# A change to a kernel

A Trainium2 kernel in Tile for eight cores. Each change is traced through the code before it is run; then its result is given, and at the end why.

## The inputs

From the reference program:

~~~python
kernel_name = 'mk_prb_d1_jaxref_r8_c470a9'
~~~

The reference program's inputs, by name, type and shape, before any split over the cores:

~~~text
L0_attn_x: bfloat16 [16, 512, 128]
L0_attn_Wq: bfloat16 [128, 1024]
L0_attn_Wk: bfloat16 [128, 1024]
L0_attn_Wv: bfloat16 [128, 1024]
L0_attn_Wo: bfloat16 [1024, 128]
L0_attn_bo: bfloat16 [128]
L0_attn_rel_pos_bias: bfloat16 [16, 128]
L0_ffn_wqkv: bfloat16 [2, 128, 1536]
L0_ffn_q_scale: bfloat16 [2, 64]
L0_ffn_k_scale: bfloat16 [2, 64]
L0_ffn_wo: bfloat16 [2, 512, 128]
L0_ffn_ln_g: bfloat16 [2, 128]
L0_ffn_ln_b: bfloat16 [2, 128]
L0_ffn_w1: bfloat16 [2, 128, 682]
L0_ffn_b1: bfloat16 [2, 682]
L0_ffn_w2: bfloat16 [2, 341, 128]
L0_ffn_b2: bfloat16 [2, 128]
~~~

## The kernel

This version passes the check below.

~~~python
import numpy as np
import ml_dtypes
from concourse import mybir
import concourse.bass as bass
from concourse.libnrt import PhysicalAddress, get_dma_mask_from_physical, logical_to_physical_core_id
A = mybir.AluOpType
AF = mybir.ActivationFunctionType
BF = mybir.dt.bfloat16
F32 = mybir.dt.float32
NEG = -30000.0
def input_shard_spec():
    return {"L0_attn_x": (("core_a", "core_b", "hbm"), None, None)}
def _consts():
    c = {}
    c["ident"] = np.eye(128)
    c["center"] = np.eye(128) - 1.0 / 128
    c["mean"] = np.full((128, 128), 1.0 / 128)
    r = np.arange(128)[:, None] - 64
    q = np.arange(64)[None, :]
    ok = (r <= q) & (q <= r + 64)
    m = np.where(ok, 0.0, NEG)
    m0 = np.where(ok & (r >= 0), 0.0, NEG)
    c["mask"] = np.concatenate([m0] + [m] * 7, axis=1)
    sel = np.zeros((128, 4, 128))
    for j in range(4):
        for p in range(128):
            for o in range(128):
                if o // 8 == j * 4 + p // 32:
                    sel[p, j, o] = 1.0
    c["sel"] = sel.reshape(128, 512)
    n, dh = 512, 64
    half_idx = np.arange(0, dh, 2, dtype=np.float32)
    inv_freq = (1.0 / 10000.0 ** (half_idx / dh)).astype(np.float32)
    t = np.arange(n, dtype=np.float32)
    fr = t[:, None] * inv_freq[None, :]
    base = (half_idx + 0.4 * dh) / (1.4 * dh)
    power = (t - n // 2) / 32.0
    sc = base[None, :] ** power[:, None]
    cos, sin = np.cos(fr), np.sin(fr)
    for nm, a in (("cq", cos * sc), ("sq", sin * sc), ("ck", cos / sc), ("sk", sin / sc)):
        c[nm] = np.tile(a.T, (4, 1))
    offs, parts, o = {}, [], 0
    for k, v in c.items():
        offs[k] = (o, v.shape[1])
        parts.append(v)
        o += v.shape[1]
    return offs, np.concatenate(parts, axis=1).astype(ml_dtypes.bfloat16)
def kernel(tc, ins, outs):
    nc = tc.nc
    out = outs[0]
    x = ins["L0_attn_x"]
    offs, cnp = _consts()
    cdram = nc.inline_tensor(cnp, name="kconst")
    NC = cnp.shape[1]
    SMALL = offs["cq"][0]
    from contextlib import ExitStack
    with ExitStack() as es:
        cp = es.enter_context(tc.sbuf_pool(name="const", bufs=1))
        wp = es.enter_context(tc.sbuf_pool(name="work", bufs=2))
        pS = es.enter_context(tc.psum_pool(name="psS", bufs=2))
        pF = es.enter_context(tc.psum_pool(name="psF", bufs=2))
        def stile(shape=(128, 2, 512), dt=F32):
            return pS.tile([*shape], dt, name="s", tag="s")
        def ftile(shape=(128, 2, 512), dt=F32):
            return pF.tile([*shape], dt, name="f", tag="f")
        def nosync(frm, to):
            tc.add_manual_dep(frm, to.name, mybir.DependencyInfo(mybir.DependencyClass.NoSync, mybir.DependencyReason.DATA), reason="table order")
        def act(*a, **k):
            i = nc.scalar.activation(*a, **k)
            ins = getattr(i, "ins", i)
            return ins
        pes = ExitStack()
        pp = pes.enter_context(tc.sbuf_pool(name="pro", bufs=1))
        nc.scalar.preload_act_table_set("natural_log_exp_and_others")
        xt = pp.tile([128, 8, 128], BF, name="xt")
        nc.sync.dma_start(out=xt[:].rearrange("p (b m) c -> p b m c", b=2), in_=x[:, :, :].rearrange("b (p m) c -> p b m c", m=4))
        cs = cp.tile([128, SMALL], BF, name="cs")
        ct = pp.tile([128, NC - SMALL], BF, name="ct")
        nc.scalar.dma_start(out=cs[:, :SMALL], in_=cdram[:, :SMALL])
        def C(k):
            o, n = offs[k]
            return cs[:, o:o + n] if o < SMALL else ct[:, o - SMALL:o - SMALL + n]
        wraw = []
        wvf = []
        for l in range(2):
            wraw.append(pp.tile([128, 1024], BF, name=f"wraw{l}"))
            wvf.append(cp.tile([128, 512], BF, name=f"wvf{l}"))
        wq = cp.tile([128, 1024], BF, name="wq")
        wk = cp.tile([128, 1024], BF, name="wk")
        wv = cp.tile([128, 1024], BF, name="wv")
        nc.sync.dma_start(out=wraw[0][:], in_=ins["L0_ffn_wqkv"][0, :, 0:1024])
        nc.scalar.dma_start(out=wv[:], in_=ins["L0_attn_Wv"][:, :])
        nc.sync.dma_start(out=wvf[0][:], in_=ins["L0_ffn_wqkv"][0, :, 1024:1536])
        nc.scalar.dma_start(out=wq[:], in_=ins["L0_attn_Wq"][:, :])
        nc.sync.dma_start(out=wk[:], in_=ins["L0_attn_Wk"][:, :])
        nc.sync.dma_start(out=ct[:], in_=cdram[:, SMALL:])
        rows = pp.tile([32, 128], BF, name="rows")
        nc.vector.memset(rows[:], 0.0)
        relb = cp.tile([16, 128], BF, name="relb")
        for ti, nm in enumerate(("L0_ffn_q_scale", "L0_ffn_k_scale")):
            src = ins[nm][:, :].rearrange("l (f d) -> (l f) d", f=2).unsqueeze(1).to_broadcast([4, 4, 32])
            nc.sync.dma_start(out=rows[ti * 4:ti * 4 + 4, :].rearrange("r (h d) -> r h d", h=4), in_=src)
        nc.sync.dma_start(out=rows[8:10, :], in_=ins["L0_ffn_ln_g"][:, :])
        nc.sync.dma_start(out=rows[10:12, :], in_=ins["L0_ffn_ln_b"][:, :])
        nc.sync.dma_start(out=rows[12:14, :], in_=ins["L0_ffn_b2"][:, :])
        b1v = ins["L0_ffn_b1"][:, :].rearrange("l (a j) -> (l a) j", a=2)
        for k, n in enumerate((128, 128, 85)):
            nc.sync.dma_start(out=rows[14 + k * 4:18 + k * 4, 0:n], in_=b1v[:, k * 128:k * 128 + n])
        nc.sync.dma_start(out=relb[:], in_=ins["L0_attn_rel_pos_bias"][:, :])
        nc.sync.dma_start(out=wraw[1][:], in_=ins["L0_ffn_wqkv"][1, :, 0:1024])
        nc.sync.dma_start(out=wvf[1][:], in_=ins["L0_ffn_wqkv"][1, :, 1024:1536])
        w1a = pp.tile([128, 2, 682], BF, name="w1a")
        nc.sync.dma_start(out=w1a[:], in_=ins["L0_ffn_w1"][:, :, :].rearrange("l p c -> p l c"))
        w1s = [w1a[:, 0], w1a[:, 1]]
        wo2, w2s = [], []
        for l in range(2):
            t = cp.tile([128, 4, 128], BF, name=f"wo2{l}")
            nc.sync.dma_start(out=t[:], in_=ins["L0_ffn_wo"][l, :, :].rearrange("(k p) c -> p k c", p=128))
            wo2.append(t)
            t = cp.tile([128, 3, 128], BF, name=f"w2{l}")
            nc.sync.dma_start(out=t[:, 0:2, :], in_=ins["L0_ffn_w2"][l, 0:256, :].rearrange("(k p) c -> p k c", p=128))
            nc.sync.dma_start(out=t[:85, 2, :], in_=ins["L0_ffn_w2"][l, 256:341, :])
            w2s.append(t)
        wo = cp.tile([128, 8, 128], BF, name="wo")
        nc.sync.dma_start(out=wo[:], in_=ins["L0_attn_Wo"][:, :].rearrange("(k p) c -> p k c", p=128))
        bob = cp.tile([128, 2, 128], BF, name="bob")
        nc.sync.dma_start(out=bob[:, 0, :], in_=ins["L0_attn_bo"][:].partition_broadcast(128))
        nc.sync.dma_start(out=bob[:, 1, :], in_=ins["L0_ffn_b2"][1, :].partition_broadcast(128))
        gath = [nc.dram_tensor(f"gath{b}", [8, 128, 512], BF) for b in range(2)]
        zt = cp.tile([128, 64], BF, name="zt")
        nc.gpsimd.memset(zt[:], 0.0)
        def zero_gath(b, after):
            i = nc.sync.dma_start(out=gath[b][:, :, :].flatten().rearrange("(q k f) -> q k f", q=128, f=64), in_=zt[:].unsqueeze(1).to_broadcast([128, 64, 64]))
            nosync(getattr(i, "ins", i), getattr(after, "ins", after))
        ident = C("ident")
        eps5 = cp.tile([128, 1], F32, name="eps5")
        nc.vector.memset(eps5[:], 1e-5)
        eps30 = cp.tile([128, 1], F32, name="eps30")
        nc.vector.memset(eps30[:], 1e-30)
        st = cp.tile([128, 8, 6], F32, name="st")
        mv = cp.tile([128, 8, 2], F32, name="mv")
        for t in range(8):
            nc.vector.bn_stats(out=st[:, t, :], in_=xt[:, t, :])
        for t in range(8):
            nc.vector.bn_aggr(out=mv[:, t, :], in_=st[:, t, :])
        lv = cp.tile([128, 8], F32, name="lv")
        rs = cp.tile([128, 8], F32, name="rs")
        act(lv[:], mv[:, :, 1], AF.Ln, bias=eps5[:, 0:1])
        act(rs[:], lv[:], AF.Exp, scale=-0.5)
        xn = pp.tile([128, 8, 128], BF, name="xn")
        for t in range(8):
            nc.vector.tensor_scalar(out=xn[:, t, :], in0=xt[:, t, :], scalar1=mv[:, t, 0:1], scalar2=rs[:, t:t + 1],
                                    op0=A.subtract, op1=A.mult)
        xnT = cp.tile([128, 1024], BF, name="xnT")
        hT0 = cp.tile([128, 2, 512], BF, name="hT")
        hT = [hT0, hT0]
        nc.gpsimd.memset(hT0[64:128, :, 0:1], 0.0)
        xnp = ftile([128, 1024], BF)
        for t in range(8):
            nc.tensor.transpose(xnp[:, t * 128:(t + 1) * 128], xn[:, t, :], ident)
        nc.vector.tensor_copy(xnT[:].rearrange("c (b p m) -> c b p m", b=2, m=4), xnp[:].rearrange("c (b m p) -> c b p m", b=2, m=4))
        def shift_into(dst, src, b, eng):
            eng.tensor_copy(dst[0:64, b, :], src[0:64, b * 512:(b + 1) * 512])
            eng.tensor_copy(dst[64:128, b, 1:512], src[64:128, b * 512:b * 512 + 511])
        shift_into(hT[0], xnT, 0, nc.vector)
        shift_into(hT[0], xnT, 1, nc.vector)
        cvp = stile([128, 32], BF)
        nc.tensor.transpose(cvp[:], rows[:], ident[0:32, 0:32])
        cv = cp.tile([128, 32], F32, name="cv")
        nc.vector.tensor_copy(cv[:], cvp[:])
        ncv = cp.tile([128, 8], F32, name="ncv")
        nc.vector.tensor_scalar(out=ncv[:], in0=cv[:, 0:8], scalar1=-1.0, scalar2=None, op0=A.mult)
        lnbb = cp.tile([128, 2], BF, name="lnbb")
        nc.vector.tensor_copy(lnbb[:], cv[:, 10:12])
        lngf = cv[:, 8:10]
        b2f = cv[:, 12:14]
        wqk = []
        tabs = []
        w1p = []
        b1p = []
        for l in range(2):
            t = cp.tile([128, 2, 2, 2, 128], BF, name=f"wqk{l}")
            for ty in range(2):
                for g in range(2):
                    nc.gpsimd.tensor_copy(
                        t[:, ty, g].rearrange("p f (h d) -> p f h d", h=4),
                        wraw[l][:, ty * 512 + g * 256:ty * 512 + g * 256 + 256].rearrange("p (h f d) -> p f h d", h=4, f=2))
            wqk.append(t)
            tt = cp.tile([128, 2, 2, 2, 512], BF, name=f"tab{l}")
            for ty, (cn, sn) in enumerate((("cq", "sq"), ("ck", "sk"))):
                nc.vector.tensor_scalar(out=tt[:, ty, 0, 0, :], in0=C(cn), scalar1=cv[:, ty * 4 + l * 2:ty * 4 + l * 2 + 1], scalar2=None, op0=A.mult)
                nc.vector.tensor_scalar(out=tt[:, ty, 0, 1, :], in0=C(cn), scalar1=cv[:, ty * 4 + l * 2 + 1:ty * 4 + l * 2 + 2], scalar2=None, op0=A.mult)
                nc.vector.tensor_scalar(out=tt[:, ty, 1, 0, :], in0=C(sn), scalar1=ncv[:, ty * 4 + l * 2 + 1:ty * 4 + l * 2 + 2], scalar2=None, op0=A.mult)
                nc.vector.tensor_scalar(out=tt[:, ty, 1, 1, :], in0=C(sn), scalar1=cv[:, ty * 4 + l * 2:ty * 4 + l * 2 + 1], scalar2=None, op0=A.mult)
            tabs.append(tt)
        HB = [(0, 128), (128, 128), (256, 85)]
        for l in range(2):
            bp = stile([128, 6])
            nc.vector.memset(bp[:], 0.0)
            for ag in range(2):
                for k, (o, n) in enumerate(HB):
                    nc.tensor.matmul(bp[:n, ag * 3 + k:ag * 3 + k + 1], w1s[l][:, ag * 341 + o:ag * 341 + o + n],
                                     lnbb[:, l:l + 1], start=True, stop=True)
            bb = cp.tile([128, 6], F32, name=f"b1p{l}")
            nc.vector.tensor_tensor(out=bb[:].rearrange("p (a k) -> p a k", a=2), in0=bp[:].rearrange("p (a k) -> p a k", a=2), in1=cv[:, 14:26].rearrange("p (k l a) -> p l a k", k=3, l=2)[:, l], op=A.add)
            b1p.append(bb)
            t = cp.tile([128, 682], BF, name=f"w1p{l}")
            nc.vector.tensor_scalar(out=t[:], in0=w1s[l], scalar1=lngf[:, l:l + 1], scalar2=None, op0=A.mult)
            w1p.append(t)
        xb = cp.tile([128, 8, 128], F32, name="xb")
        nc.gpsimd.tensor_tensor(out=bob[:, 0, :], in0=bob[:, 0, :], in1=bob[:, 1, :], op=A.add)
        nc.gpsimd.tensor_tensor(out=xb[:], in0=xt[:], in1=bob[:, 0:1, :].to_broadcast([128, 8, 128]), op=A.add)
        nb0 = cp.tile([16, 1], F32, name="nb0")
        nc.vector.tensor_scalar(out=nb0[:], in0=relb[:, 0:1], scalar1=-1.0 / 64, scalar2=None, op0=A.mult)
        erow = cp.tile([16, 384], BF, name="erow")
        nc.vector.memset(erow[:, 0:128], 1.0)
        nc.vector.memset(erow[:, 256:384], 0.0)
        act(erow[:, 128:256], relb[:], AF.Exp, scale=1.0 / 64, bias=nb0[:, 0:1])
        escr = nc.dram_tensor("escr", [16, 384], BF)
        nc.sync.dma_start(out=escr[:, :], in_=erow[:])
        EB = cp.tile([128, 16, 256], BF, name="EB")
        hank = bass.AP(tensor=escr, offset=0, ap=[[1, 128], [384, 16], [1, 256]])
        nc.sync.dma_start(out=EB[:], in_=hank)
        KP = [cp.tile([128, 2, 2, 576], BF, name=f"KP{b}") for b in range(2)]
        QP = [cp.tile([128, 2, 2, 512], BF, name=f"QP{b}") for b in range(2)]
        VO = [cp.tile([128, 4, 8, 65], BF, name=f"VO{b}") for b in range(2)]
        VE = [cp.tile([128, 4, 8, 65], BF, name=f"VE{b}") for b in range(2)]
        VA = cp.tile([128, 8, 16, 65], BF, name="VA")
        for b in range(2):
            nc.gpsimd.memset(KP[b][:, :, :, 0:64], 0.0)
            nc.gpsimd.memset(VO[b][:, :, :, 64:65], 1.0)
            nc.gpsimd.memset(VE[b][0:64, 0, :, :], 0.0)
        nc.gpsimd.memset(VA[:, :, :, 64:65], 1.0)
        pes.close()
        cp2 = es.enter_context(tc.sbuf_pool(name="const2", bufs=1, reuse_waits="tile"))
        x1 = cp2.tile([128, 1024], BF, name="x1T")
        x1T = [x1, x1]
        x2T = [cp2.tile([128, 1024], BF, name="x2T")]
        gT2 = cp.tile([128, 3, 2, 512], BF, name="gT")
        OT0 = cp2.tile([128, 8, 512], BF, name="OTA")
        OTA = [OT0, OT0]
        def normalize(o, dst, tag):
            rc = wp.tile([128, 2, 4, 1], F32, name=tag, bufs=3)
            nc.vector.reciprocal(rc[:], o[:, :, :, 64:65])
            nc.vector.tensor_tensor(out=dst.rearrange("p m (h d) -> p h m d", h=2), in0=o[:, :, :, 0:64],
                                    in1=rc[:].to_broadcast([128, 2, 4, 64]), op=A.mult)
        def oview(t):
            return t[:, :, 0:260].rearrange("p h (m d) -> p h m d", m=4)
        rnd = {}
        def ffn_qkv(l, b):
            h = hT0[:, b, :]
            XS = {}
            SQS = {}
            for ty in range(2):
                for g in range(2):
                    X = wp.tile([128, 2, 512], BF, name="X", bufs=5)
                    SQ = wp.tile([128, 2, 512], BF, name="SQ", bufs=3)
                    XS[ty, g] = X
                    SQS[ty, g] = SQ
                    p = ftile()
                    for f in range(2):
                        nc.tensor.matmul(p[:, f, :], wqk[l][:, ty, g, f, :], h, start=True, stop=True)
                    act(X[:], p[:], AF.Copy)
                    nc.vector.tensor_tensor(out=SQ[:], in0=X[:], in1=X[:], op=A.mult)
                    yield
            for mm in range(2):
                p = ftile()
                for m in range(2):
                    nc.tensor.matmul(p[:, m, :], h[:, (mm * 2 + m) * 128:(mm * 2 + m + 1) * 128], wvf[l][:], start=True, stop=True)
                act(VO[b][:, mm * 2:mm * 2 + 2, :, 0:64], p[:].rearrange("p m (h d) -> p m h d", h=8), AF.Copy)
                yield
            pn = ftile()[:, 0, :]
            i = 0
            for ty in range(2):
                for g in range(2):
                    for f in range(2):
                        nc.tensor.matmul(pn, C("sel")[:, (ty * 2 + g) * 128:(ty * 2 + g + 1) * 128], SQS[ty, g][:, f, :],
                                         start=(i == 0), stop=(i == 7))
                        i += 1
            nc.sync.dma_start(out=VE[b][64:128, :], in_=VO[b][0:64, :])
            nc.sync.dma_start(out=VE[b][0:64, 1:4], in_=VO[b][64:128, 0:3])
            yield
            ln = wp.tile([128, 512], F32, name="ln", bufs=1)
            act(ln[:], pn, AF.Ln, bias=eps30[:, 0:1])
            rn = wp.tile([128, 512], BF, name="rn", bufs=2)
            act(rn[:], ln[:], AF.Exp, scale=-0.5)
            nc.vector.tensor_scalar(out=rn[:], in0=rn[:], scalar1=1e12, scalar2=None, op0=A.min)
            RN = wp.tile([128, 4, 512], BF, name="RN", bufs=2)
            for j in range(4):
                rnd[l, b] = nc.sync.dma_start(out=RN[:, j, :], in_=rn[j * 32:j * 32 + 32:8, :].unsqueeze(1).to_broadcast([4, 32, 512]))
            for g in range(2):
                for ty in range(2):
                    Xv = XS[ty, g][:]
                    XH = XS[ty, g]
                    nc.vector.tensor_tensor(out=XH[:], in0=Xv, in1=RN[:, ty * 2 + g:ty * 2 + g + 1, :].to_broadcast([128, 2, 512]), op=A.mult)
                    m1 = wp.tile([128, 2, 512], BF, name="m1", bufs=1)
                    m2 = wp.tile([128, 2, 512], BF, name="m2", bufs=1)
                    nc.vector.tensor_tensor(out=m1[:], in0=XH[:], in1=tabs[l][:, ty, 0], op=A.mult)
                    nc.vector.tensor_tensor(out=m2[:], in0=XH[:, ::-1, :], in1=tabs[l][:, ty, 1], op=A.mult)
                    dst = QP[b][:, g] if ty == 0 else KP[b][:, g, :, 64:576]
                    (nc.gpsimd if g else nc.vector).tensor_tensor(out=dst, in0=m1[:], in1=m2[:], op=A.add)
        def ffn_attn(l, b):
            O = wp.tile([128, 4, 512], BF, name="Of", bufs=2)
            Pj = {}
            def sim(g, hp):
                S = ftile()
                for h in range(2):
                    nc.tensor.matmul(S[:, h, :], ident, C("mask"), start=True, stop=False)
                for w in range(8):
                    for f in range(2):
                        for hh in range(2):
                            h = hp * 2 + hh
                            nc.tensor.matmul(S[:, hh, w * 64:w * 64 + 64],
                                             KP[b][32 * h:32 * h + 32, g, f, w * 64:w * 64 + 128],
                                             QP[b][32 * h:32 * h + 32, g, f, w * 64:w * 64 + 64],
                                             start=False, stop=(f == 1 and w == 7), tile_position=(32 * h, 0))
                P = wp.tile([128, 2, 512], BF, name="Pf", bufs=3)
                act(P[:], S[:], AF.Exp, scale=8.0)
                Pj[g, hp] = P
            def pv(g, hp):
                P = Pj.pop((g, hp))
                o = oview(ftile())
                for hh in range(2):
                    hd = g * 4 + hp * 2 + hh
                    for w in range(8):
                        V = VE[b] if w % 2 == 0 else VO[b]
                        nc.tensor.matmul(o[(w % 2) * 64:(w % 2) * 64 + 64, hh, w // 2, :], P[:, hh, w * 64:w * 64 + 64],
                                         V[:, w // 2, hd, :], start=True, stop=True)
                normalize(o, O[:, :, (g * 4 + hp * 2) * 64:(g * 4 + hp * 2 + 2) * 64], "rcf")
            js = [(g, hp) for g in range(2) for hp in range(2)]
            sim(*js[0])
            yield
            for i in range(1, 4):
                sim(*js[i])
                yield
                pv(*js[i - 1])
                yield
            pv(*js[3])
            yield
            yield from ffn_o(l, b, O)
        def ffn_o(l, b, O):
            OT = O
            tp = ftile([128, 4, 512], BF)
            for k in range(4):
                for m in range(4):
                    nc.tensor.transpose(tp[:, k, m * 128:(m + 1) * 128], O[:, m, k * 128:(k + 1) * 128], ident)
            nc.vector.tensor_copy(OT[:, 0:2, :], tp[:, 0:2, :])
            act(OT[:, 2:4, :], tp[:, 2:4, :], AF.Copy)
            yield
            y = ftile()[:, 0, :]
            for k in range(4):
                nc.tensor.matmul(y, wo2[l][:, k, :], OT[:, k, :], start=(k == 0), stop=(k == 3))
            res = xnT if l == 0 else x2T[0]
            nc.vector.tensor_tensor(out=x1[:, b * 512:(b + 1) * 512], in0=y, in1=res[:, b * 512:(b + 1) * 512], op=A.add)
            shift_into(h20, x1, b, nc.vector)
            yield
        h20 = cp.tile([128, 2, 512], BF, name="h2")
        nc.gpsimd.memset(h20[64:128, :, 0:1], 0.0)
        hns = cp.tile([128, 2, 512], BF, name="hns")
        def ffn_ln(l, b):
            hv = ftile()
            hc, va = hv[:, 0, :], hv[:, 1, :]
            nc.tensor.matmul(hc, C("center"), h20[:, b, :], start=True, stop=True)
            sq = wp.tile([128, 512], BF, name="lsq", bufs=1)
            act(sq[:], hc, AF.Square)
            nc.tensor.matmul(va, C("mean"), sq[:], start=True, stop=True)
            ln = wp.tile([128, 512], F32, name="ln", bufs=1)
            act(ln[:], va, AF.Ln, bias=eps5[:, 0:1])
            rstd = wp.tile([128, 512], BF, name="rstd", bufs=1)
            act(rstd[:], ln[:], AF.Exp, scale=-0.5)
            nc.vector.tensor_tensor(out=hns[:, b, :], in0=hc, in1=rstd[:], op=A.mult)
            yield
        def ffn_mlp(l, b):
            T1 = ftile()
            T2 = ftile()
            pgs = [T1[:, 0, :], T1[:, 1, :], T2[:, 0, :]]
            for k, (o, n) in enumerate(HB):
                mm = nc.tensor.matmul(pgs[k][:n, :], w1p[l][:, 341 + o:341 + o + n], hns[:, b, :], start=True, stop=True)
            for k, (o, n) in enumerate(HB):
                pg = pgs[k]
                gi = act(gT2[:n, k, b, :], pg[:n, :], AF.Gelu, bias=b1p[l][:n, 3 + k:4 + k])
                if k == 0:
                    nosync(gi, getattr(mm, "ins", mm))
                else:
                    nosync(gi, gp)
                gp = gi
            t = nc.scalar.preload_act_table_set("natural_log_exp_and_others")
            t = getattr(t, "ins", t)
            nosync(t, gi)
            yield
            T3 = ftile()
            pas = [T2[:, 1, :], T3[:, 0, :], T3[:, 1, :]]
            for k, (o, n) in enumerate(HB):
                pa = pas[k]
                nc.tensor.matmul(pa[:n, :], w1p[l][:, o:o + n], hns[:, b, :], start=True, stop=True)
                nc.vector.scalar_tensor_tensor(out=gT2[:n, k, b, :], in0=pa[:n, :], scalar=b1p[l][:n, k:k + 1], in1=gT2[:n, k, b, :],
                                               op0=A.add, op1=A.mult)
            yield
            if l == 0:
                y = ftile()[:, 0, :]
                for k, (o, n) in enumerate(HB):
                    nc.tensor.matmul(y, w2s[l][:n, k, :], gT2[:n, k, b, :], start=(k == 0), stop=(k == 2))
                nc.vector.scalar_tensor_tensor(out=x2T[0][:, b * 512:(b + 1) * 512], in0=y, scalar=b2f[:, l:l + 1],
                                               in1=x1[:, b * 512:(b + 1) * 512], op0=A.add, op1=A.add)
                shift_into(hT0, x2T[0], b, nc.vector)
                yield
        def attn_v(t):
            p = stile()
            for hf in range(2):
                nc.tensor.matmul(p[:, hf, :], xnT[:, t * 128:(t + 1) * 128], wv[:, hf * 512:(hf + 1) * 512], start=True, stop=True)
            act(VA[:, t, :, 0:64], p[:].rearrange("p f (h d) -> p (f h) d", h=8), AF.Copy)
        Ps = {}
        QKs = {}
        def attn_qk(b, pr):
            QK = wp.tile([128, 2, 512], BF, name="QK", bufs=2)
            QKs[b, pr] = QK
            p = stile()
            for i, w in enumerate((wq, wk)):
                nc.tensor.matmul(p[:, i, :], w[:, pr * 128:(pr + 1) * 128], xnT[:, b * 512:(b + 1) * 512], start=True, stop=True)
                if i:
                    act(QK[:, i, :], p[:, i, :], AF.Copy)
                else:
                    nc.vector.tensor_copy(QK[:, i, :], p[:, i, :])
        SEGS = [[(0, 512, 0)], [(1, 384, 0), (3, 128, 384)], [(2, 256, 0)]]
        def attn_s(b, pr, i):
            QK = QKs[b, pr]
            if i == 0:
                Ps[b, pr] = wp.tile([128, 2, 3, 512], BF, name="Pa", bufs=3)
            P = Ps[b, pr]
            S = stile()
            tot = 0
            for kb, n, o in SEGS[i]:
                tot += n
                for h in range(2):
                    nc.tensor.matmul(S[:, h, o:o + n], QK[64 * h:64 * h + 64, 1, kb * 128:(kb + 1) * 128],
                                     QK[64 * h:64 * h + 64, 0, kb * 128:kb * 128 + n], start=True, stop=True)
            act(P[:, :, i, 0:tot], S[:, :, 0:tot], AF.Exp, scale=1.0 / 64)
            if i == 1:
                nc.vector.tensor_tensor(out=P[:, :, 1, 384:512], in0=P[:, :, 1, 384:512], in1=EB[:, pr * 2:pr * 2 + 2, 255:127:-1], op=A.mult)
            if i == 2:
                eb = EB[:, pr * 2:pr * 2 + 2, ::-1]
                nc.gpsimd.tensor_tensor(out=P[:, :, :, 0:256], in0=P[:, :, :, 0:256],
                                        in1=eb.unsqueeze(2).to_broadcast([128, 2, 3, 256]), op=A.mult)
        OAs = {}
        def attn_pv(b, pr):
            P = Ps.pop((b, pr))
            OA = wp.tile([128, 4, 128], BF, name="OA", bufs=2)
            OAs[b, pr] = OA
            o = oview(stile())
            for h in range(2):
                hd = pr * 2 + h
                for qt in range(4):
                    for kb in range(qt + 1):
                        if kb < 3:
                            lt = P[:, h, kb, (qt - kb) * 128:(qt - kb + 1) * 128]
                        else:
                            lt = P[:, h, 1, 384:512]
                        nc.tensor.matmul(o[:, h, qt, :], lt, VA[:, b * 4 + kb, hd, :], start=(kb == 0), stop=(kb == qt))
            normalize(o, OA[:], "rca")
        def attn_tp(b, pr):
            OA = OAs.pop((b, pr))
            tp = stile([128, 512], BF)
            for m in range(4):
                nc.tensor.transpose(tp[:, m * 128:(m + 1) * 128], OA[:, m, :], ident)
            nc.vector.tensor_copy(OT0[:, pr, :], tp[:])
        ot = [cp.tile([128, 512], BF, name=f"outt{b}") for b in range(2)]
        def attn_out(b):
            y = stile([128, 4, 128])
            for m in range(4):
                for k in range(8):
                    nc.tensor.matmul(y[:, m, :], OT0[:, k, m::4], wo[:, k, :], start=(k == 0), stop=(k == 7))
            nc.vector.tensor_tensor(out=xb[:, b * 4:b * 4 + 4, :], in0=y[:], in1=xb[:, b * 4:b * 4 + 4, :], op=A.add)
        def final(b):
            y = ftile([128, 4, 128])
            for m in range(4):
                ops = [(gT2[:n, k, b, m::4], w2s[1][:n, k, :]) for k, (o, n) in enumerate(HB)]
                ops += [(x1[:, b * 512 + m:(b + 1) * 512:4], ident)]
                for i, (l_, r_) in enumerate(ops):
                    nc.tensor.matmul(y[:, m, :], l_, r_, start=(i == 0), stop=(i == len(ops) - 1))
            nc.vector.tensor_tensor(out=ot[b][:].rearrange("p (m c) -> p m c", m=4), in0=y[:], in1=xb[:, b * 4:b * 4 + 4, :], op=A.add)
        pairs = [(b, pr) for b in range(2) for pr in range(8)]
        outdone = [False, False]
        def attn_units():
            attn_qk(*pairs[0])
            yield
            for t in range(4):
                attn_v(t)
                yield
            for i in range(16 + 2):
                if i + 1 < 16:
                    attn_qk(*pairs[i + 1])
                    yield
                if i < 16:
                    attn_s(*pairs[i], 0)
                    yield
                    attn_s(*pairs[i], 1)
                    yield
                if i >= 2:
                    attn_pv(*pairs[i - 2])
                    yield
                if i < 16:
                    attn_s(*pairs[i], 2)
                    yield
                if i >= 2:
                    b, pr = pairs[i - 2]
                    attn_tp(b, pr)
                    yield
                    if pr == 7:
                        attn_out(b)
                        outdone[b] = True
                        yield
                if 2 <= i < 6:
                    attn_v(4 + i - 2)
                    yield
        def ffn_units(b):
            for l in range(2):
                yield from ffn_qkv(l, b)
                yield from ffn_attn(l, b)
                yield from ffn_ln(l, b)
                yield from ffn_mlp(l, b)
        outv = out[:, :, :].rearrange("(r b) t c -> b r (t c)", b=2)
        def gather(cc, b):
            for arm in tc.SwitchCoreId([mybir.EngineType.Pool], n=512):
                node = arm.node_id_4
                phys = [logical_to_physical_core_id(arm.logical - arm.logical % 8 + r, node, trn_type="TRN2") for r in range(8)]
                rank = arm.logical % 8
                to = PhysicalAddress.from_phys(phys[0], node_id=node)
                cc.remote_dma(gath[b][rank, :, :], ot[b][:], remote_sem=cc.sems[b], pid=to.pnc, routing_id=to.rid,
                              dma_engine_mask=get_dma_mask_from_physical(phys[rank], phys[0]))
                if rank == 0:
                    tot = sum(bin(get_dma_mask_from_physical(p, phys[0])).count("1") for p in phys)
                    cc.wait_inc(cc.sems[b], tot, acquire=[gath[b][:, :, :]])
        def store(b):
            i = nc.sync.dma_start(out=outv[b], in_=gath[b][:, :, :].rearrange("r p f -> r (p f)"))
            after = rnd[1, 1]
            nosync(getattr(i, "ins", i), getattr(after, "ins", after))
        au, f0, f1 = attn_units(), ffn_units(0), ffn_units(1)
        def steps(g, n=1):
            for _ in range(n):
                if next(g, "end") == "end":
                    return False
            return True
        steps(f0, 12)
        while steps(f0):
            steps(f1)
        while steps(f1):
            pass
        zero_gath(0, rnd[0, 1])
        zero_gath(1, rnd[0, 1])
        while not outdone[0]:
            steps(au)
        final(0)
        with tc.collective(replica_groups=[list(range(8))], shared_outs=[g_[:, :, :] for g_ in gath], sems=2) as cc:
            cc.wait_entry_barrier(synchronizes=[g_[:, :, :] for g_ in gath])
            gather(cc, 0)
            store(0)
            while steps(au):
                pass
            final(1)
            gather(cc, 1)
            store(1)
~~~

## The check

Each version is built for the chip and then run in the instruction-level simulator with its race detector on. The run must end, and the outputs must be finite and agree with the reference within bounds. A version can fail by a data race, a semaphore race, a deadlock, NaN or inf, wrong values, a read of memory that it has not written, or a refusal by the build. The simulator fills memory that was never written with NaN and refuses most reads of bytes that still belong to an earlier tile. Tile gives a tile its slot at its first write; tiles of one tag take their slots in the order in which the code first writes them, while other ready work may be reordered; a deadlock over slots is found when the kernel is built.

## Change 1, to the kernel above

~~~diff
--- before.py
+++ after.py
@@ -540,7 +540,7 @@
                 if next(g, "end") == "end":
                     return False
             return True
-        steps(f0, 12)
+        steps(f0, 0)
         while steps(f0):
             steps(f1)
         while steps(f1):
~~~

### Trace

1. The diff has one hunk. `steps(f0, 12)` becomes `steps(f0, 0)`, so the twelve leading steps of generator `f0` are gone and `while steps(f0): steps(f1)` starts with both generators at their beginning. It alters no shape or index. It alters the emission order of the two FFN chains, and so the first-write order of tags they share, among them `X` (bufs=5), `SQ` (bufs=3), `ln`, `Pf` and the PSUM tag `f` (bufs=2).

2. Is `steps(f0, 0)` itself legal? `for _ in range(n)` with n=0 runs no trip and returns True, and the result is unused. The call is empty, and no name is lost: `rnd[0, 1]` is still set before `zero_gath` uses it, as both loops run their generators to the end.

3. Old alignment. One layer of `ffn_units` yields 7 times in `ffn_qkv` (4 projections, 2 V, 1 norm), 8 in `ffn_attn`, 2 in `ffn_o`, 1 in `ffn_ln`, and 3 (l=0) or 2 (l=1) in `ffn_mlp`. Layer 0 is 21 steps and layer 1 is 20. With the lead of 12, `f0` was in attention while `f1` did its steps 1 to 8 of `ffn_qkv`. Layer-1 qkv of `f0` is steps 22 to 29, paired with `f1` steps 10 to 17, which are attention and `ffn_o`. Layer-1 qkv of `f1`, steps 22 to 29, pairs with `f0` steps 34 to 41. Thus the two qkv phases never overlapped, and at most one set of four live `X` tiles was being built.

4. New alignment, first trips. Trip 1: `f0` emits X(0,0), then `f1` emits X(0,0). Trip 2: `f0` X(0,1), `f1` X(0,1). Trip 3: `f0` X(1,0), `f1` X(1,0). Trip 4: X(1,1) for each. First writes of tag `X`, by `act(X[:], p[:], AF.Copy)`, are therefore eight in alternation, over five slots.

5. When is the oldest slot freed? `f0` X(0,0) is read by the SQ multiply and again, after the seventh yield, by `nc.vector.tensor_tensor(out=XH[:], in0=Xv, ... RN...)` with `XH = XS[ty, g]`, then by the `m1` and `m2` products. So it is held until the rotary stage of `f0`.

6. What does that stage need? `RN` comes from `rn`, from `ln`, from `pn`. `pn` is one accumulation of eight matmuls over `SQS[ty, g]` for all four (ty, g), ending at `stop=(i == 7)`. SQ(1,1) is `X*X` of `f0` X(1,1). So freeing `f0` X(0,0) requires `f0` X(1,1) to have been written.

7. Can `f0` X(1,1) get a slot? It is the seventh first write of the tag. The first five fill the slots: `f0` 00, `f1` 00, `f0` 01, `f1` 01, `f0` 10. The sixth, `f1` X(1,0), needs one of these five released. The three of `f0` wait on `f0` X(1,1) by step 6; the two of `f1` wait on `f1` X(1,1), the eighth, by the same chain. The sixth waits for the seventh or eighth, and tiles of one tag are first written in code order. The cycle closes.

8. Could reordering of ready work break it? Work that may move forward must be ready, and no rotary operation is ready without a complete `pn`. `attn_units` is emitted later and touches neither tag. Even letting `f0` X(1,1) pass ahead would not suffice: `pn` needs an `f` tile, and in tag order that comes after the projection tiles of both chains, including `f1` p(1,0), whose reader is the blocked sixth `act`.

9. Does `SQ` with 3 slots for four tiles refute the method, since one chain alone also overfills it? For one chain the fourth SQ waits for SQ(0,0), which is freed by the first two `pn` matmuls; those need only SQ(0,0) and a `pn` bank, and the projection and V banks drain through `act` without needing SQ. That wait resolves partway through the accumulation. `X` has no such early release, because its last reader needs the finished sum.

10. Remaining places. `gT2`, `hT0`, `h20`, `hns` and `x1` are split by `b`, so alignment does not mix their data. `gath`, the semaphores and the collective are unchanged and come later.

11. Forecast: the slot cycle on `X` is certain on every schedule that keeps tag order, arises in layer 0, and is met when the kernel is built, ahead of any numerical or race fault. A deadlock is expected.

Verdict before the run: it deadlocks (chance of passing: 3 in 100).

### Result

The version deadlocked.

~~~text
concourse.bass_interp.DeadlockException: Deadlock detected!
Tile X_349 (needed by I-354, InstActivation from kernel.py::69) is waiting for a slot of tag 'X' (without tag= or offset=, a tile's tag is its name) of pool 'work' (bufs=5); all of that tag's slots are held by X_314, X_321, X_328, X_335, X_342.
Tile f_365 (needed by I-366, InstMatmult from kernel.py::262) is waiting for a slot of tag 'f' (without tag= or offset=, a tile's tag is its name) of pool 'psF' (bufs=2); all of that tag's slots are held by f_351, f_358.
Tile SQ_336 (needed by I-341, InstTensorTensor from kernel.py::264) is waiting for a slot of tag 'SQ' (without tag= or offset=, a tile's tag is its name) of pool 'work' (bufs=3); all of that tag's slots are held by SQ_315, SQ_322, SQ_329.
If the tiles on a line above must be live at the same time, raise bufs= for their tag or give some of them another tag.
Core 0, ins I-348, InstTensorTensor from kernel.py::264 deadlocked waiting for instruction I-341, InstTensorTensor from kernel.py::264 to start in instruction I-348
Core 0, ins I-355, InstTensorTensor from kernel.py::264 deadlocked waiting for instruction I-354, InstActivation from kernel.py::69 to complete in instruction I-355
Core 0, ins I-355, InstTensorTensor from kernel.py::264 deadlocked waiting for instruction I-348, InstTensorTensor from kernel.py::264 to start in instruction I-355
Core 0, ins I-361, InstActivation from kernel.py::69 deadlocked waiting for instruction I-354, InstActivation from kernel.py::69 to start in instruction I-361
Core 0, ins I-362, InstTensorTensor from kernel.py::264 deadlocked waiting for instruction I-361, InstActivation from kernel.py::69 to complete in instruction I-362
Core 0, ins I-367, InstMatmult from kernel.py::262 deadlocked waiting for instruction I-366, InstMatmult from kernel.py::262 to start in instruction I-367
[cut]
~~~

## Trying a fix

Step 7 already found the cycle: X_349, first written by I-354, is the sixth X tile behind X_314, X_321, X_328, X_335 and X_342. The other two lines, f_365 and SQ_336, are waits beside it. A repair must finish one chain's ffn_qkv before the other writes its second X.

~~~diff
--- before.py
+++ after.py
@@ -263,5 +263,4 @@
                     act(X[:], p[:], AF.Copy)
                     nc.vector.tensor_tensor(out=SQ[:], in0=X[:], in1=X[:], op=A.mult)
-                    yield
             for mm in range(2):
                 p = ftile()
@@ -269,5 +268,4 @@
                     nc.tensor.matmul(p[:, m, :], h[:, (mm * 2 + m) * 128:(mm * 2 + m + 1) * 128], wvf[l][:], start=True, stop=True)
                 act(VO[b][:, mm * 2:mm * 2 + 2, :, 0:64], p[:].rearrange("p m (h d) -> p m h d", h=8), AF.Copy)
-                yield
             pn = ftile()[:, 0, :]
             i = 0
@@ -280,5 +278,4 @@
             nc.sync.dma_start(out=VE[b][64:128, :], in_=VO[b][0:64, :])
             nc.sync.dma_start(out=VE[b][0:64, 1:4], in_=VO[b][64:128, 0:3])
-            yield
             ln = wp.tile([128, 512], F32, name="ln", bufs=1)
             act(ln[:], pn, AF.Ln, bias=eps30[:, 0:1])
@@ -300,4 +297,5 @@
                     dst = QP[b][:, g] if ty == 0 else KP[b][:, g, :, 64:576]
                     (nc.gpsimd if g else nc.vector).tensor_tensor(out=dst, in0=m1[:], in1=m2[:], op=A.add)
+            yield
         def ffn_attn(l, b):
             O = wp.tile([128, 4, 512], BF, name="Of", bufs=2)
~~~

Each ffn_qkv is now one step, so f1's second X waits only for f0's rotary work, whose f tiles all come earlier. No bytes are added. The new risk is aligned attention and MLP: the fourth Pf waits for a pv whose f tile finds the other slot free, and f1's T2 waits for f0's first pa product, which needs no new f tile. Both waits end, so a pass is likely. Chance of passing: 87 in 100.

The patched version passed the check.

The pass confirms that finishing each `ffn_qkv` in one step breaks the cycle; the patched version was not run on a chip. The patch cures the fault and keeps the zero lead, but gives up interleaving inside `ffn_qkv`. "A repair must finish one chain's ffn_qkv before the other writes its second X" is too strong: the message itself names raising `bufs=` or another tag. The four hunks ran only together, so none is proven alone.

## Why change 1 failed

The rule that decides is that tiles of one tag are first written in code order, which the check states; here the first five fill the slots, and the last readers of each depend on a later first write of the tag. Before the change, the lead of twelve protected these lines: in both layers one chain's rotary products were emitted before the other chain began its `ffn_qkv`, so never more than one chain's four `X` tiles awaited a sum.

On a chip. The build stops while the instructions are being ordered, so no program exists and nothing reaches a chip.

The trace in hindsight. The forecast was right, by the right cause. Steps 6 and 7 decided it. Step 8 rightly named the `f` tile of the blocked `act` as a second barrier; it is f_351.

Step 3 is false in "`f0` was in attention while `f1` did its steps 1 to 8": those pair with `f0` steps 13 to 20, and only 13 to 15 are attention; 16 and 17 are `ffn_o`, 18 `ffn_ln`, 19 and 20 `ffn_mlp`. Its conclusion that the qkv phases never overlapped holds.

Step 9 treated `SQ` for one chain only; the message lists SQ_336 as waiting too. The patched version keeps three `SQ` slots and passes with each chain's four tiles written together. Whether `SQ` would block in the alternating order with more `X` slots is not run.

To carry over. When a change alters the lead between two interleaved generators that share a pool tag, list that tag's first writes in emission order. For each first write that finds all `bufs` slots held, check that at least one holder has last readers that depend on neither that write nor a later first write of the tag, directly or through anything else they wait for, another tag's slots and first-write order included. A dependence on a first write of the tag that still finds a free slot is harmless: one chain's four `X` tiles fit in five slots.
